# A change to a kernel

A Trainium2 kernel in Tile. Each change is traced through the code before it is run; then its result is given, and at the end why.

## The inputs

The reference program's inputs, by name, type and shape:

~~~text
x: float32 [4, 1024, 256]
ctx_1024: float32 [4, 77, 256]
_lenS2: int32 [4]
L0_attn_ln_w: float32 [256]
L0_attn_ln_b: float32 [256]
L0_attn_Wq: float32 [256, 256]
L0_attn_Wk: float32 [256, 256]
L0_attn_Wv: float32 [256, 512]
L0_attn_conv_q: float32 [256, 4]
L0_attn_conv_k: float32 [256, 4]
L0_attn_conv_v: float32 [512, 4]
L0_attn_Wb: float32 [256, 4]
L0_attn_Wa: float32 [256, 4]
L0_attn_A_log: float32 [4]
L0_attn_dt_bias: float32 [4]
L0_attn_Wg: float32 [256, 512]
L0_attn_norm_w: float32 [128]
L0_attn_Wo: float32 [512, 256]
L0_xattn_Wq: float32 [256, 1024]
L0_xattn_Wk: float32 [256, 1024]
L0_xattn_Wv: float32 [256, 1024]
L0_xattn_Wo: float32 [1024, 256]
L0_xattn_q_norm_w: float32 [64]
L0_xattn_k_norm_w: float32 [64]
L0_ffn_router_w: float32 [8, 256]
L0_ffn_gate_w: float32 [8, 256, 512]
L0_ffn_gate_b: float32 [8, 512]
L0_ffn_up_w: float32 [8, 256, 512]
L0_ffn_up_b: float32 [8, 512]
L0_ffn_down_w: float32 [8, 512, 256]
L0_ffn_down_b: float32 [8, 256]
~~~

## The kernel

This version passes the check below.

~~~python
from contextlib import ExitStack
import numpy as np
import concourse.bass as bass
import concourse.tile as tile
from concourse import mybir
from concourse._compat import with_exitstack
F32 = mybir.dt.float32
I32 = mybir.dt.int32
AF = mybir.ActivationFunctionType
ALU = mybir.AluOpType
AX = mybir.AxisListType
PSUM = bass.MemoryType.PSUM
P = 128
B, T, D = 4, 1024, 256
NS = T // P
KC = D // P
H, HK, HV = 4, 64, 128
DV = H * HV
NCH = (2 * D + DV) // P
NQK = 2 * D // P
KCONV = 4
HALO = KCONV - 1
XH, XD, SC = 16, 64, 77
XC = XH * XD // P
NE, FF = 8, 512
FC = FF // P
EPS = 1e-5
LEVELS = (2, 4, 8, 16, 32, 64)
C_LNW, C_LNB = 0, KC
C_CONV = 2 * KC
C_XQ = C_CONV + NCH * KCONV
C_XK = C_XQ + 1
C_GB = C_XK + 1
C_UB = C_GB + NE * FC
NCOLS = C_UB + NE * FC
R_ALOG, R_DT, R_NW = 0, H, 2 * H
NROWS = 2 * H + HV
K_ID, K_LE, K_GT, K_NGE, K_ONE, K_M1, K_M1T = range(7)
K_LEV = 7
NSQ = K_LEV + len(LEVELS)
N_POS, N_PART, N_HEAD = 0, SC, SC + 1
N_LT = N_HEAD + 2
NNARROW = N_LT + NE * NE
def _consts():
    k = np.arange(P)[:, None]
    c = np.arange(P)[None, :]
    def level(m):
        return (k // m == c // m + 1) & ((c // m) % 2 == 0)
    sq = np.zeros((NSQ, P, P), np.float32)
    sq[K_ID] = k == c
    sq[K_LE] = k <= c
    sq[K_GT] = k > c
    sq[K_NGE] = -1.0 * (c >= k)
    sq[K_ONE] = 1.0
    sq[K_M1] = level(1)
    sq[K_M1T] = level(1).T
    for n, m in enumerate(LEVELS):
        sq[K_LEV + n] = level(m)
    narrow = np.zeros((P, NNARROW), np.float32)
    narrow[:, N_POS : N_POS + SC] = np.arange(SC)
    narrow[:, N_PART] = np.arange(P)
    narrow[:, N_HEAD : N_HEAD + 2] = k // XD == np.arange(2)
    e = np.arange(NE)
    narrow[:, N_LT:] = (e[None, :] < e[:, None]).reshape(-1)
    return np.ascontiguousarray(sq.transpose(1, 0, 2)), narrow
@with_exitstack
def kernel_body(ctx: ExitStack, tc: tile.TileContext, a: dict, out: bass.AP, upto=3):
    nc = tc.nc
    mm = nc.tensor.matmul
    def bc(ap, shape):
        return ap.to_broadcast(shape)
    const = ctx.enter_context(tc.tile_pool(name="const", bufs=1))
    keep = ctx.enter_context(tc.tile_pool(name="keep", bufs=1))
    ps_pool = ctx.enter_context(tc.tile_pool(name="ps", bufs=8, space=PSUM))
    def bank(name):
        return ps_pool.tile([P, 512], F32, tag="bank", name=name)
    sq = const.tile([P, NSQ, P], F32, name="sq")
    nc.sync.dma_start(out=sq, in_=a["consts"])
    nw = const.tile([P, NNARROW], F32, name="nw")
    nc.sync.dma_start(out=nw, in_=a["narrow"])
    cols = const.tile([P, NCOLS], F32, name="cols")
    nc.sync.dma_start(out=cols, in_=a["cols"])
    rows = const.tile([P, NROWS], F32, name="rows")
    nc.sync.dma_start(out=rows, in_=a["rows"])
    ident, le, gt, nge, ones = (sq[:, n, :] for n in (K_ID, K_LE, K_GT, K_NGE, K_ONE))
    nhalf = const.tile([P, 64], F32, name="nhalf")
    nc.gpsimd.memset(nhalf, -0.5)
    xs = []
    for i in range(NS):
        xt = keep.tile([P, B, D], F32, tag=f"xs{i}", name=f"xs{i}")
        nc.sync.dma_start(out=xt, in_=a["x"][:, i * P : (i + 1) * P, :].rearrange("b p d -> p b d"))
        xs.append(xt)
    def rsqrt(pool, src, n, eps, scale, name):
        r = pool.tile([P, n], F32, tag=name, name=name, bufs=4)
        nc.vector.tensor_scalar(r, src, scale, eps, ALU.mult, ALU.add)
        nc.gpsimd.tensor_tensor(r, r, nhalf[:, :n], ALU.pow)
        return r
    def moments(pool, src, name):
        st = pool.tile([P, 6], F32, tag=f"st{name}", name=f"st{name}", bufs=4)
        mv = pool.tile([P, 2], F32, tag=f"mv{name}", name=f"mv{name}", bufs=4)
        nc.vector.bn_stats(st, src)
        nc.vector.bn_aggr(mv, st)
        return mv
    def layernorm(pool, dst, src, name):
        mv = moments(pool, src, name)
        r = rsqrt(pool, mv[:, 1:2], 1, EPS, 1.0, f"rs{name}")
        nc.vector.tensor_scalar(dst, src, mv[:, 0:1], r, ALU.subtract, ALU.mult)
    def dump():
        for i in range(NS):
            nc.sync.dma_start(
                out=out[:, i * P : (i + 1) * P, :].rearrange("b p d -> p b d"), in_=xs[i]
            )
    def interleave(*gens):
        gens = list(gens)
        while gens:
            for g in list(gens):
                if next(g, gens) is gens:
                    gens.remove(g)
    scan_scope, proj_scope = ExitStack(), ExitStack()
    wp = scan_scope.enter_context(tc.tile_pool(name="dw", bufs=1))
    wk = scan_scope.enter_context(tc.tile_pool(name="dwk", bufs=2))
    slab = scan_scope.enter_context(tc.tile_pool(name="dslab", bufs=2))
    pj = proj_scope.enter_context(tc.tile_pool(name="pj", bufs=1, side="right"))
    wqkv = pj.tile([P, KC, NCH * P], F32, name="wqkv")
    wba = pj.tile([P, KC, 2 * H], F32, name="wba")
    off = 0
    for name, n in (("L0_attn_Wq", D), ("L0_attn_Wk", D), ("L0_attn_Wv", DV)):
        nc.scalar.dma_start(
            out=wqkv[:, :, off : off + n], in_=a[name].rearrange("(c p) n -> p c n", p=P)
        )
        off += n
    nc.scalar.dma_start(out=wba, in_=a["wba"].rearrange("(c p) n -> p c n", p=P))
    wg = wp.tile([P, KC, DV], F32, name="wg")
    nc.scalar.dma_start(out=wg, in_=a["L0_attn_Wg"].rearrange("(c p) n -> p c n", p=P))
    wo = wp.tile([P, H, D], F32, name="wo")
    nc.scalar.dma_start(out=wo, in_=a["L0_attn_Wo"].rearrange("(h p) n -> p h n", p=P))
    nega = pj.tile([P, H], F32, name="nega")
    nc.scalar.activation(nega, rows[:, R_ALOG : R_ALOG + H], AF.Exp)
    nc.vector.tensor_scalar(nega, nega, 1e30, -1.0, ALU.min, ALU.mult)
    state = []
    for b in range(B):
        s = wp.tile([P, 2, 2 * HV], F32, tag=f"state{b}", name=f"state{b}")
        nc.gpsimd.memset(s, 0.0)
        state.append(s)
    halo = pj.tile([P, NCH, B, HALO], F32, name="halo")
    nc.gpsimd.memset(halo, 0.0)
    def project(i, made):
        nT = slab.tile([P, KC, B * P], F32, tag="nT", name="nT")
        nrm = []
        for b in range(B):
            n = pj.tile([P, D], F32, tag="nrm", name="nrm", bufs=4)
            layernorm(slab, n, xs[i][:, b, :], "a")
            nrm.append(n)
        for c in range(KC):
            pt = bank("pt")
            for b in range(B):
                nc.tensor.transpose(
                    pt[:, b * P : (b + 1) * P], nrm[b][:, c * P : (c + 1) * P], ident
                )
            yield
            nc.vector.tensor_scalar(
                nT[:, c, :],
                pt,
                cols[:, C_LNW + c : C_LNW + c + 1],
                cols[:, C_LNB + c : C_LNB + c + 1],
                ALU.mult,
                ALU.add,
            )
        pb = bank("pb")
        pba = pb[:, 0 : B * 2 * H].rearrange("p (b n) -> p b n", b=B)
        for b in range(B):
            for kc in range(KC):
                mm(
                    pba[:, b, :],
                    lhsT=nT[:, kc, b * P : (b + 1) * P],
                    rhs=wba[:, kc, :],
                    start=kc == 0,
                    stop=kc == KC - 1,
                )
        yield
        def small(name):
            return slab.tile([P, B, H], F32, tag=name, name=name)
        beta, za, u, s, s2, p, g = (small(n) for n in ("beta", "za", "u", "s", "s2", "p", "g"))
        nc.scalar.activation(beta, pba[:, :, 0:H], AF.Exp, scale=-1.0)
        nc.vector.tensor_tensor(
            za,
            pba[:, :, H : 2 * H],
            bc(rows[:, R_DT : R_DT + H].unsqueeze(1), [P, B, H]),
            ALU.add,
        )
        nc.vector.tensor_scalar_add(beta, beta, 1.0)
        nc.vector.reciprocal(beta, beta)
        nc.vector.scalar_tensor_tensor(u, za, -1.0, za, ALU.mult, ALU.max)
        nc.scalar.activation(u, u, AF.Exp, scale=-1.0)
        nc.vector.tensor_scalar_add(s, u, 2.0)
        nc.vector.reciprocal(s, s)
        nc.vector.tensor_tensor(s, s, u, ALU.mult)
        nc.vector.tensor_tensor(s2, s, s, ALU.mult)
        nc.vector.tensor_scalar_mul(p, s2, 1.0 / 17)
        for k in (15, 13, 11, 9, 7, 5, 3):
            nc.vector.scalar_tensor_tensor(p, p, 1.0 / k, s2, ALU.add, ALU.mult)
        nc.vector.scalar_tensor_tensor(p, p, 1.0, s, ALU.add, ALU.mult)
        nc.vector.tensor_scalar_max(za, za, 0.0)
        nc.vector.scalar_tensor_tensor(g, p, 2.0, za, ALU.mult, ALU.add)
        nc.vector.tensor_tensor(g, g, bc(nega.unsqueeze(1), [P, B, H]), ALU.mult)
        nc.vector.tensor_scalar_max(g, g, -1e30)
        pd = bank("pd")
        for n, m in enumerate((le, gt, ones)):
            mm(
                pd[:, n * B * H : (n + 1) * B * H],
                lhsT=m,
                rhs=g.rearrange("p b h -> p (b h)"),
                start=True,
                stop=True,
            )
        yield
        ex = slab.tile([P, 3, B, H], F32, tag="ex", name="ex")
        nc.scalar.activation(ex.rearrange("p n b h -> p (n b h)"), pd[:, 0 : 3 * B * H], AF.Exp)
        nb, cw, cd = (small(n) for n in ("nb", "cw", "cd"))
        nc.vector.tensor_scalar_mul(nb, beta, -1.0)
        nc.vector.tensor_scalar_mul(cw, ex[:, 0], -1.0)
        nc.vector.tensor_tensor(cd, ex[:, 1], beta, ALU.mult)
        el = slab.tile([P, B, 2], F32, tag="el", name="el")
        whole = ex[:, 2].rearrange("p b (r q) -> p b r q", q=2)
        for par in range(2):
            h0 = par * HK
            nc.vector.tensor_copy(el[h0 : h0 + HK], whole[h0 : h0 + HK, :, :, par])
        chans = []
        for c in range(NCH):
            pp = bank("pp")
            for kc in range(KC):
                mm(
                    pp,
                    lhsT=wqkv[:, kc, c * P : (c + 1) * P],
                    rhs=nT[:, kc, :],
                    start=kc == 0,
                    stop=kc == KC - 1,
                )
            yield
            pre = pj.tile([P, B, HALO + P], F32, tag="pre", name="pre", bufs=3)
            nc.gpsimd.tensor_copy(pre[:, :, 0:HALO], halo[:, c])
            nc.scalar.copy(pre[:, :, HALO:], pp.rearrange("p (b t) -> p b t", b=B))
            nc.gpsimd.tensor_copy(halo[:, c], pre[:, :, P : P + HALO])
            acc = pj.tile([P, B, P], F32, tag="acc", name="acc", bufs=2)
            w0 = C_CONV + c * KCONV
            nc.vector.tensor_scalar_mul(acc, pre[:, :, 0:P], cols[:, w0 : w0 + 1])
            for j in range(1, KCONV):
                nc.vector.scalar_tensor_tensor(
                    acc, pre[:, :, j : j + P], cols[:, w0 + j : w0 + j + 1], acc, ALU.mult, ALU.add
                )
            ch = pj.tile([P, B, P], F32, tag=f"ch{c}", name="ch")
            nc.scalar.activation(ch, acc, AF.Silu)
            chans.append(ch)
        made.update(nT=nT, chans=chans, g=g, ex=ex, nb=nb, cw=cw, cd=cd, el=el)
    def work(name, shape, **kw):
        return wk.tile(shape, F32, tag=name, name=name, **kw)
    def scale(dst, src, by, n):
        nc.gpsimd.tensor_tensor(dst, src, bc(by.unsqueeze(2), [P, H, n]), ALU.mult)
    def prepare(b, made, t):
        g, ex, chans = made["g"], made["ex"], made["chans"]
        pt = bank("ptok")
        for c in range(NQK):
            nc.tensor.transpose(pt[:, c * P : (c + 1) * P], chans[c][:, b, :], ident)
        gm = work("gm", [P, H, P], bufs=1)
        nc.gpsimd.tensor_tensor(
            gm, bc(le.unsqueeze(1), [P, H, P]), bc(g[:, b, :].unsqueeze(2), [P, H, P]), ALU.mult
        )
        yield
        pt3 = pt.rearrange("p (h d) -> p h d", d=HK)
        sqr = work("sqr", [P, 2 * H, HK])
        nc.scalar.activation(sqr, pt3, AF.Square)
        ss = slab.tile([P, 2 * H], F32, tag="ss", name="ss", bufs=4)
        nc.vector.tensor_reduce(ss, sqr, AX.X, ALU.add)
        rr = rsqrt(slab, ss, 2 * H, 1e-6, 1.0, "rr")
        nc.gpsimd.tensor_scalar_mul(rr[:, 0:H], rr[:, 0:H], HK**-0.5)
        pe = bank("pe")
        mm(pe, lhsT=gt, rhs=gm.rearrange("p h t -> p (h t)"), start=True, stop=True)
        ee = work("ee", [P, H, 2, P])
        nc.scalar.activation(ee[:, :, 0, :], pe.rearrange("p (h t) -> p h t", h=H), AF.Exp)
        scale(ee[:, :, 0, :], ee[:, :, 0, :], made["nb"][:, b, :], P)
        nc.gpsimd.tensor_tensor(
            ee[:, :, 1, :], ee[:, :, 0, :], bc(nge.unsqueeze(1), [P, H, P]), ALU.mult
        )
        yield
        qk = work("qk", [P, 2 * H, HK])
        nc.vector.tensor_tensor(qk, pt3, bc(rr.unsqueeze(2), [P, 2 * H, HK]), ALU.mult)
        t["kw"], t["kd"] = work("kw", [P, H, HK], bufs=4), work("kd", [P, H, HK], bufs=4)
        qd = work("qd", [P, H, HK])
        scale(qd, qk[:, :H], ex[:, 0, b, :], HK)
        scale(t["kw"], qk[:, H:], made["cw"][:, b, :], HK)
        scale(t["kd"], qk[:, H:], made["cd"][:, b, :], HK)
        pv = bank("pv")
        for c in range(H):
            nc.tensor.transpose(pv[:, c * P : (c + 1) * P], chans[NQK + c][:, b, :], ident)
        yield
        t["vt"] = work("vt", [P, H, HV], bufs=4)
        nc.scalar.copy(t["vt"].rearrange("p h v -> p (h v)"), pv)
        pq = bank("pq")
        for r in range(2):
            for n, h0 in enumerate((H, 0)):
                nc.tensor.transpose(
                    pq[:, (2 * r + n) * P : (2 * r + n + 1) * P],
                    qk[:, h0 + 2 * r : h0 + 2 * r + 2, :].rearrange("p h d -> p (h d)"),
                    ident,
                )
        yield
        kqT = work("kqT", [P, 2, 2, P])
        nc.scalar.copy(kqT.rearrange("p r n t -> p (r n t)"), pq)
        pqd = bank("pqd")
        for r in range(2):
            nc.tensor.transpose(
                pqd[:, r * P : (r + 1) * P],
                qd[:, 2 * r : 2 * r + 2, :].rearrange("p h d -> p (h d)"),
                ident,
            )
        yield
        t["qdT"] = work("qdT", [P, 2, P], bufs=4)
        nc.scalar.copy(t["qdT"].rearrange("p r t -> p (r t)"), pqd[:, 0 : 2 * P])
        t["bp"] = bp = work("bp", [P, H, 2, P], bufs=4)
        for par in range(2):
            h0 = par * HK
            pk = bank("pk")
            for r in range(2):
                mm(
                    pk[:, r * 2 * P : (r + 1) * 2 * P],
                    lhsT=kqT[h0 : h0 + HK, r, 0, :],
                    rhs=kqT[h0 : h0 + HK, r, :, :].rearrange("p n t -> p (n t)"),
                    start=True,
                    stop=True,
                )
            yield
            nc.vector.tensor_tensor(
                bp.rearrange("p (r q) n t -> p r q (n t)", q=2)[:, :, par, :],
                pk.rearrange("p (r x) -> p r x", r=2),
                ee.rearrange("p (r q) n t -> p r q (n t)", q=2)[:, :, par, :],
                ALU.mult,
            )
    def invert(t):
        bp = t["bp"]
        pw = bank("pw")
        for h in range(H):
            nc.tensor.transpose(pw[:, h * P : (h + 1) * P], bp[:, h, 0, :], ident)
        tr = work("tr", [P, H, P], bufs=4)
        t["tt"] = tt = work("tt", [P, H, P], bufs=4)
        ib = bc(ident.unsqueeze(1), [P, H, P])
        m1, m1t = (bc(sq[:, n, :].unsqueeze(1), [P, H, P]) for n in (K_M1, K_M1T))
        nc.gpsimd.tensor_tensor(tt, bp[:, :, 0, :], m1t, ALU.mult)
        nc.gpsimd.tensor_tensor(tt, tt, ib, ALU.add)
        yield
        nc.vector.tensor_tensor(tr, pw.rearrange("p (h t) -> p h t", h=H), m1, ALU.mult)
        nc.vector.tensor_tensor(tr, tr, ib, ALU.add)
        for n, m in enumerate(LEVELS):
            def half(x, k, m=m):
                return x.rearrange("p h (j k m) -> p h j k m", k=2, m=m)[:, :, :, k, :]
            pl = bank("pl")
            for h in range(H):
                mm(
                    pl[:, h * HK : (h + 1) * HK],
                    lhsT=bp[:, h, 0, :],
                    rhs=half(tr, 0)[:, h],
                    start=True,
                    stop=True,
                )
            p1 = work("p1", [P, H, P], bufs=4)
            nc.gpsimd.memset(half(p1, 1), 0.0)
            yield
            mask = half(sq[:, K_LEV + n : K_LEV + n + 1, :], 0)
            nc.vector.tensor_tensor(
                half(p1, 0),
                pl[:, 0 : H * HK].rearrange("p (h j m) -> p h j m", h=H, m=m),
                bc(mask, [P, H, HK // m, m]),
                ALU.mult,
            )
            pu = bank("pu")
            for h in range(H):
                if m < P // 2:
                    mm(
                        pu[:, h * HK : (h + 1) * HK],
                        lhsT=tt[:, h, :],
                        rhs=half(p1, 0)[:, h],
                        start=True,
                        stop=True,
                    )
                mm(
                    pu[:, (H + h) * HK : (H + h + 1) * HK],
                    lhsT=p1[:, h, :],
                    rhs=half(tt, 1)[:, h],
                    start=True,
                    stop=True,
                )
            yield
            for k, x in ((0, tr), (1, tt)):
                if k == 1 or m < P // 2:
                    nc.vector.tensor_tensor(
                        half(x, k),
                        half(x, k),
                        pu[:, k * H * HK : (k + 1) * H * HK].rearrange(
                            "p (h j m) -> p h j m", h=H, m=m
                        ),
                        ALU.add,
                    )
    def scan(i, b, made, t):
        tt, bp, nT = t["tt"], t["bp"], made["nT"]
        pwt = bank("pwt")
        for h in range(H):
            h0 = (h % 2) * HK
            mm(
                pwt[h0 : h0 + HK, (h // 2) * P : (h // 2 + 1) * P],
                lhsT=t["kw"][:, h, :],
                rhs=tt[:, h, :],
                start=True,
                stop=True,
            )
        yield
        wt = work("wt", [P, 2, P])
        nc.scalar.copy(wt.rearrange("p r t -> p (r t)"), pwt[:, 0 : 2 * P])
        py = bank("py")
        for h in range(H):
            mm(
                py[:, h * HV : (h + 1) * HV],
                lhsT=tt[:, h, :],
                rhs=t["vt"][:, h, :],
                start=h == 0,
                stop=False,
            )
        for r in range(2):
            mm(
                py[:, r * 2 * HV : (r + 1) * 2 * HV],
                lhsT=wt[:, r, :],
                rhs=state[b][:, r, :],
                start=False,
                stop=r == 1,
            )
        yield
        y = work("p1", [P, H, HV], bufs=4)
        nc.vector.tensor_copy(y.rearrange("p h v -> p (h v)"), py)
        po = bank("po")
        for r in range(2):
            mm(
                po[:, r * 2 * HV : (r + 1) * 2 * HV],
                lhsT=t["qdT"][:, r, :],
                rhs=state[b][:, r, :],
                start=r == 0,
                stop=False,
            )
        for h in range(H):
            mm(
                po[:, h * HV : (h + 1) * HV],
                lhsT=bp[:, h, 1, :],
                rhs=y[:, h, :],
                start=False,
                stop=h == H - 1,
            )
        pst = bank("pst")
        for h in range(H):
            h0 = (h % 2) * HK
            mm(
                pst[h0 : h0 + HK, (h // 2) * HV : (h // 2 + 1) * HV],
                lhsT=t["kd"][:, h, :],
                rhs=y[:, h, :],
                start=True,
                stop=True,
            )
        for h in range(H):
            r, q = h // 2, h % 2
            s = state[b][q * HK : (q + 1) * HK, r, q * HV : (q + 1) * HV]
            nc.vector.scalar_tensor_tensor(
                s,
                s,
                made["el"][q * HK : (q + 1) * HK, b, r : r + 1],
                pst[q * HK : (q + 1) * HK, r * HV : (r + 1) * HV],
                ALU.mult,
                ALU.add,
            )
        yield
        po3 = po.rearrange("p (h v) -> p h v", h=H)
        osq = work("sqr", [P, H, HV])
        nc.scalar.activation(osq, po3, AF.Square)
        so = slab.tile([P, H], F32, tag="so", name="so", bufs=4)
        nc.vector.tensor_reduce(so, osq, AX.X, ALU.add)
        ro = rsqrt(slab, so, H, EPS, 1.0 / HV, "ro")
        yield
        pg = bank("pg")
        for kc in range(KC):
            mm(
                pg,
                lhsT=nT[:, kc, b * P : (b + 1) * P],
                rhs=wg[:, kc, :],
                start=kc == 0,
                stop=kc == KC - 1,
            )
        sg = work("sg", [P, H, HV])
        nc.scalar.activation(sg, pg.rearrange("p (h v) -> p h v", h=H), AF.Silu)
        nc.gpsimd.tensor_tensor(
            sg, sg, bc(rows[:, R_NW : R_NW + HV].unsqueeze(1), [P, H, HV]), ALU.mult
        )
        og = work("tr", [P, H, HV], bufs=4)
        nc.vector.tensor_tensor(og, po3, bc(ro.unsqueeze(2), [P, H, HV]), ALU.mult)
        nc.gpsimd.tensor_tensor(og, og, sg, ALU.mult)
        yield
        pot = bank("pot")
        for h in range(H):
            nc.tensor.transpose(pot[:, h * P : (h + 1) * P], og[:, h, :], ident)
        yield
        ot = work("tt", [P, H, P], bufs=4)
        nc.scalar.copy(ot.rearrange("p h t -> p (h t)"), pot)
        px = bank("px")
        for h in range(H):
            mm(px[:, 0:D], lhsT=ot[:, h, :], rhs=wo[:, h, :], start=h == 0, stop=h == H - 1)
        yield
        x1 = work("x1", [P, D])
        nc.vector.scalar_tensor_tensor(x1, xs[i][:, b, :], 2.0, px[:, 0:D], ALU.mult, ALU.add)
        layernorm(slab, xs[i][:, b, :], x1, "b")
    made = [{} for _ in range(NS)]
    interleave(project(0, made[0]))
    for i in range(NS):
        t = [{} for _ in range(B)]
        for b in range(0, B, 2):
            interleave(prepare(b, made[i], t[b]), prepare(b + 1, made[i], t[b + 1]))
        ahead = [project(i + 1, made[i + 1])] if i + 1 < NS else []
        interleave(*ahead, *(invert(t[b]) for b in range(B)))
        interleave(*(scan(i, b, made[i], t[b]) for b in range(B)))
        if i + 2 == NS:
            proj_scope.close()
            xw_scope, xkv_scope = ExitStack(), ExitStack()
            xw = xw_scope.enter_context(tc.tile_pool(name="xw", bufs=1, side="right"))
            xkv = xkv_scope.enter_context(tc.tile_pool(name="xkv", bufs=1, side="right"))
            xwq = xw.tile([P, KC, XH * XD], F32, name="xwq")
            xwo = xw.tile([P, XC, D], F32, name="xwo")
            xwk = xkv.tile([P, KC, XH * XD], F32, name="xwk")
            xwv = xkv.tile([P, KC, XH * XD], F32, name="xwv")
            for w, n in ((xwk, "Wk"), (xwv, "Wv"), (xwq, "Wq"), (xwo, "Wo")):
                nc.sync.dma_start(
                    out=w, in_=a[f"L0_xattn_{n}"].rearrange("(c p) n -> p c n", p=P)
                )
    scan_scope.close()
    if upto == 1:
        xw_scope.close(), xkv_scope.close()
        return dump()
    ew = ctx.enter_context(tc.tile_pool(name="ew", bufs=2))
    def expert_weights(e):
        gw = ew.tile([P, KC, FF], F32, tag="gw", name="gw")
        uw = ew.tile([P, KC, FF], F32, tag="uw", name="uw")
        dw = ew.tile([P, FC, D], F32, tag="dw", name="dw")
        for w, n in ((gw, "gate_w"), (uw, "up_w"), (dw, "down_w")):
            nc.sync.dma_start(out=w, in_=a[f"L0_ffn_{n}"][e].rearrange("(c p) n -> p c n", p=P))
        return gw, uw, dw
    weights = {}
    x_scope = ExitStack()
    xk = x_scope.enter_context(tc.tile_pool(name="xk", bufs=1))
    xp = x_scope.enter_context(tc.tile_pool(name="xp", bufs=2))
    kbd = xk.tile([P, XC, B, 2 * SC], F32, name="kbd")
    nc.gpsimd.memset(kbd, 0.0)
    vs = xk.tile([SC, B, XH * XD], F32, name="vs")
    ctx_scope = ExitStack()
    cp = ctx_scope.enter_context(tc.tile_pool(name="cp", bufs=2))
    cx = cp.tile([SC, B, D], F32, name="cx", bufs=1)
    nc.sync.dma_start(out=cx, in_=a["ctx_1024"].rearrange("b s d -> s b d"))
    leni = cp.tile([P, B], I32, name="leni", bufs=1)
    nc.sync.dma_start(out=leni, in_=a["lens"])
    for e in range(2):
        weights[e] = expert_weights(e)
    lens = xk.tile([P, B], F32, name="lens")
    nc.vector.tensor_copy(lens, leni)
    alive = xk.tile([SC, B], F32, name="alive")
    nc.vector.tensor_scalar(alive, lens[:SC], nw[:SC, N_PART : N_PART + 1], None, ALU.is_gt)
    bias = xk.tile([P, B, SC], F32, name="bias")
    for b in range(B):
        nc.vector.tensor_scalar(
            bias[:, b, :], nw[:, N_POS : N_POS + SC], lens[:, b : b + 1], -1e9, ALU.is_ge, ALU.mult
        )
    wqk = xk.tile([P, 1], F32, name="wqk")
    nc.vector.tensor_tensor(wqk, cols[:, C_XQ : C_XQ + 1], cols[:, C_XK : C_XK + 1], ALU.mult)
    cT = cp.tile([P, KC, B * SC], F32, name="cT", bufs=1)
    for c in range(KC):
        pt = bank("pc")
        for b in range(B):
            nc.tensor.transpose(
                pt[:, b * SC : (b + 1) * SC], cx[:, b, c * P : (c + 1) * P], ident[:SC, :SC]
            )
        nc.vector.tensor_copy(cT[:, c, :], pt[:, 0 : B * SC])
    def context(b):
        def projected(w, j):
            ps = bank("pkv")
            for kc in range(KC):
                mm(
                    ps[:SC, :],
                    lhsT=cT[:, kc, b * SC : (b + 1) * SC],
                    rhs=w[:, kc, j * 512 : (j + 1) * 512],
                    start=kc == 0,
                    stop=kc == KC - 1,
                )
            return ps[:SC, :]
        for j in range(2):
            pv = projected(xwv, j)
            yield
            nc.scalar.copy(vs[:, b, j * 512 : (j + 1) * 512], pv)
        for j in range(2):
            pk = projected(xwk, j)
            yield
            pk3 = pk.rearrange("p (h d) -> p h d", d=XD)
            ksq = cp.tile([SC, XH // 2, XD], F32, tag="ksq", name="ksq")
            nc.scalar.activation(ksq, pk3, AF.Square)
            ks = cp.tile([SC, XH // 2], F32, tag="ks", name="ks")
            nc.vector.tensor_reduce(ks, ksq, AX.X, ALU.add)
            kr = cp.tile([SC, XH // 2], F32, tag="kr", name="kr")
            nc.vector.tensor_scalar(kr, ks, 1.0 / XD, EPS, ALU.mult, ALU.add)
            nc.gpsimd.tensor_tensor(kr, kr, nhalf[:SC, : XH // 2], ALU.pow)
            nc.gpsimd.tensor_scalar_mul(kr, kr, alive[:, b : b + 1])
            kn = cp.tile([SC, XH // 2, XD], F32, tag="kn", name="kn", bufs=4)
            nc.vector.tensor_tensor(kn, pk3, bc(kr.unsqueeze(2), [SC, XH // 2, XD]), ALU.mult)
            yield
            pt = bank("pkt")
            for c in range(4):
                nc.tensor.transpose(
                    pt[:, c * SC : (c + 1) * SC],
                    kn[:, 2 * c : 2 * c + 2, :].rearrange("p h d -> p (h d)"),
                    ident[:SC, :SC],
                )
            yield
            for q in range(2):
                r = slice(q * XD, (q + 1) * XD)
                nc.vector.tensor_scalar_mul(
                    kbd[r, 4 * j : 4 * j + 4, b, q * SC : (q + 1) * SC],
                    pt[r, 0 : 4 * SC].rearrange("p (c s) -> p c s", s=SC),
                    wqk[r],
                )
    interleave(*(context(b) for b in range(B)))
    ctx_scope.close()
    xkv_scope.close()
    xq = x_scope.enter_context(tc.tile_pool(name="xq", bufs=2))
    def queries(i, t):
        xT = xp.tile([P, KC, B * P], F32, tag="xT", name="xT", bufs=1)
        for c in range(KC):
            pt = bank("pxt")
            for b in range(B):
                nc.tensor.transpose(
                    pt[:, b * P : (b + 1) * P], xs[i][:, b, c * P : (c + 1) * P], ident
                )
            yield
            nc.scalar.copy(xT[:, c, :], pt)
        t["qT"] = qT = xq.tile([P, XC, B * P], F32, tag="qT", name="qT")
        pss = bank("pss")
        for c in range(XC):
            pp = bank("pq")
            for kc in range(KC):
                mm(
                    pp,
                    lhsT=xwq[:, kc, c * P : (c + 1) * P],
                    rhs=xT[:, kc, :],
                    start=kc == 0,
                    stop=kc == KC - 1,
                )
            yield
            nc.scalar.copy(qT[:, c, :], pp)
            qsq = xp.tile([P, B * P], F32, tag="qsq", name="qsq")
            nc.scalar.activation(qsq, pp, AF.Square)
            yield
            for b in range(B):
                mm(
                    pss[:, b * XH + 2 * c : b * XH + 2 * c + 2],
                    lhsT=qsq[:, b * P : (b + 1) * P],
                    rhs=nw[:, N_HEAD : N_HEAD + 2],
                    start=True,
                    stop=True,
                )
        ss = xp.tile([P, B, XH], F32, tag="qss", name="qss")
        nc.vector.tensor_copy(ss.rearrange("p b h -> p (b h)"), pss[:, 0 : B * XH])
        t["ss"] = ss
    def attend(i, b, t):
        rq = rsqrt(xp, t["ss"][:, b, :], XH, XD * EPS, 1.0, "rq")
        sc = xq.tile([P, XH, SC], F32, tag="sc", name="sc", bufs=4)
        for c0, n in ((0, 3), (3, 3), (6, 2)):
            ps = bank("psc")
            for c in range(c0, c0 + n):
                mm(
                    ps[:, (c - c0) * 2 * SC : (c - c0 + 1) * 2 * SC],
                    lhsT=t["qT"][:, c, b * P : (b + 1) * P],
                    rhs=kbd[:, c, b, :],
                    start=True,
                    stop=True,
                )
            yield
            nc.vector.tensor_tensor(
                sc[:, 2 * c0 : 2 * (c0 + n), :],
                ps[:, 0 : n * 2 * SC].rearrange("p (h s) -> p h s", s=SC),
                bc(rq[:, 2 * c0 : 2 * (c0 + n)].unsqueeze(2), [P, 2 * n, SC]),
                ALU.mult,
            )
        nc.gpsimd.tensor_tensor(sc, sc, bc(bias[:, b : b + 1, :], [P, XH, SC]), ALU.add)
        yield
        top = xp.tile([P, XH], F32, tag="top", name="top", bufs=4)
        nc.vector.tensor_reduce(top, sc, AX.X, ALU.max)
        nc.vector.tensor_tensor(sc, sc, bc(top.unsqueeze(2), [P, XH, SC]), ALU.subtract)
        nc.scalar.activation(sc, sc, AF.Exp)
        yield
        den = xp.tile([P, XH], F32, tag="den", name="den", bufs=4)
        nc.vector.tensor_reduce(den, sc, AX.X, ALU.add)
        nc.vector.reciprocal(den, den)
        nc.gpsimd.tensor_tensor(sc, sc, bc(den.unsqueeze(2), [P, XH, SC]), ALU.mult)
        yield
        oT = xp.tile([P, XC, P], F32, tag="oT", name="oT", bufs=4)
        for g in range(4):
            pt = bank("pat")
            for h in range(4):
                nc.tensor.transpose(pt[:SC, h * P : (h + 1) * P], sc[:, 4 * g + h, :], ident)
            yield
            aT = xp.tile([SC, 4, P], F32, tag="aT", name="aT", bufs=3)
            if g % 2:
                nc.scalar.copy(aT.rearrange("p h t -> p (h t)"), pt[:SC, :])
            else:
                nc.vector.tensor_copy(aT.rearrange("p h t -> p (h t)"), pt[:SC, :])
            po = bank("pav")
            for h in range(4):
                r = slice((h % 2) * XD, (h % 2 + 1) * XD)
                mm(
                    po[r, (h // 2) * P : (h // 2 + 1) * P],
                    lhsT=vs[:, b, (4 * g + h) * XD : (4 * g + h + 1) * XD],
                    rhs=aT[:, h, :],
                    start=True,
                    stop=True,
                )
            yield
            nc.scalar.copy(oT[:, 2 * g : 2 * g + 2, :].rearrange("p c t -> p (c t)"), po[:, 0 : 2 * P])
        px = bank("pxo")
        for c in range(XC):
            mm(px[:, 0:D], lhsT=oT[:, c, :], rhs=xwo[:, c, :], start=c == 0, stop=c == XC - 1)
        yield
        x2 = xp.tile([P, D], F32, tag="x2", name="x2")
        nc.vector.tensor_tensor(x2, xs[i][:, b, :], px[:, 0:D], ALU.add)
        layernorm(xp, xs[i][:, b, :], x2, "c")
    t = [{} for _ in range(NS)]
    interleave(queries(0, t[0]))
    for i in range(NS):
        ahead = [queries(i + 1, t[i + 1])] if i + 1 < NS else []
        interleave(*ahead, *(attend(i, b, t[i]) for b in range(B)))
    x_scope.close()
    xw_scope.close()
    if upto == 2:
        return dump()
    ek = ctx.enter_context(tc.tile_pool(name="ek", bufs=1))
    ep = ctx.enter_context(tc.tile_pool(name="ep", bufs=2))
    rw = ek.tile([P, KC, NE], F32, name="rw")
    nc.scalar.dma_start(out=rw, in_=a["rwT"].rearrange("(c p) e -> p c e", p=P))
    db = ek.tile([NE, D], F32, name="db")
    nc.scalar.dma_start(out=db, in_=a["L0_ffn_down_b"])
    xTs, pws = [], []
    def route(i):
        xT = ek.tile([P, KC, B * P], F32, tag=f"xT{i}", name="xT3")
        for c in range(KC):
            pt = bank("pet")
            for b in range(B):
                nc.tensor.transpose(
                    pt[:, b * P : (b + 1) * P], xs[i][:, b, c * P : (c + 1) * P], ident
                )
            nc.scalar.copy(xT[:, c, :], pt)
        xTs.append(xT)
        pr = bank("pr")
        lg = pr[:, 0 : B * NE].rearrange("p (b e) -> p b e", b=B)
        for b in range(B):
            for c in range(KC):
                mm(
                    lg[:, b, :],
                    lhsT=xT[:, c, b * P : (b + 1) * P],
                    rhs=rw[:, c, :],
                    start=c == 0,
                    stop=c == KC - 1,
                )
        pw = ek.tile([P, B, NE], F32, tag=f"pw{i}", name="pw")
        red = ep.tile([P, B], F32, tag="red", name="red")
        def over(x):
            return bc(x.unsqueeze(2), [P, B, NE])
        nc.vector.tensor_reduce(red, lg, AX.X, ALU.max)
        nc.vector.tensor_tensor(pw, lg, over(red), ALU.subtract)
        nc.scalar.activation(pw, pw, AF.Exp)
        nc.vector.tensor_reduce(red, pw, AX.X, ALU.add)
        nc.vector.reciprocal(red, red)
        nc.vector.tensor_tensor(pw, pw, over(red), ALU.mult)
        big, same = (ep.tile([P, B, NE, NE], F32, tag=n, name=n) for n in ("big", "same"))
        pj_, pe_ = bc(pw.unsqueeze(2), [P, B, NE, NE]), bc(pw.unsqueeze(3), [P, B, NE, NE])
        lt = nw[:, N_LT : N_LT + NE * NE].rearrange("p (o e j) -> p o e j", o=1, e=NE)
        nc.vector.tensor_tensor(big, pj_, pe_, ALU.is_gt)
        nc.vector.tensor_tensor(same, pj_, pe_, ALU.is_equal)
        nc.vector.tensor_tensor(same, same, bc(lt, [P, B, NE, NE]), ALU.mult)
        nc.vector.tensor_tensor(big, big, same, ALU.add)
        rank = ep.tile([P, B, NE], F32, tag="rank", name="rank")
        nc.vector.tensor_reduce(rank, big, AX.X, ALU.add)
        nc.vector.scalar_tensor_tensor(pw, rank, 1.5, pw, ALU.is_lt, ALU.mult)
        nc.vector.tensor_reduce(red, pw, AX.X, ALU.add)
        nc.vector.tensor_scalar_add(red, red, 1e-9)
        nc.vector.reciprocal(red, red)
        nc.vector.tensor_tensor(pw, pw, over(red), ALU.mult)
        pws.append(pw)
    def output_bias(i):
        pt = bank("ppt")
        for b in range(B):
            mm(
                pt[:NE, b * P : (b + 1) * P],
                lhsT=pws[i][:, b, :],
                rhs=ident,
                start=True,
                stop=True,
            )
        pT = ep.tile([NE, B * P], F32, tag="pT", name="pT")
        nc.scalar.copy(pT, pt[:NE, :])
        for r in range(B // 2):
            px = bank("pdb")
            for j in range(2):
                b = 2 * r + j
                mm(
                    px[:, j * D : (j + 1) * D],
                    lhsT=pT[:, b * P : (b + 1) * P],
                    rhs=db,
                    start=True,
                    stop=True,
                )
            x = xs[i][:, 2 * r : 2 * r + 2, :]
            nc.vector.tensor_tensor(x, x, px.rearrange("p (b d) -> p b d", b=2), ALU.add)
    def hidden(e, i):
        gw, uw, _ = weights[e]
        hT = ep.tile([P, FC, B * P], F32, tag="hT", name="hT")
        for f in range(FC):
            pg, pu = bank("pgt"), bank("pup")
            for ps, w in ((pg, gw), (pu, uw)):
                for c in range(KC):
                    mm(
                        ps,
                        lhsT=w[:, c, f * P : (f + 1) * P],
                        rhs=xTs[i][:, c, :],
                        start=c == 0,
                        stop=c == KC - 1,
                    )
            k = e * FC + f
            sg = ep.tile([P, B * P], F32, tag="sg", name="sge", bufs=3)
            nc.scalar.activation(sg, pg, AF.Silu, bias=cols[:, C_GB + k : C_GB + k + 1])
            nc.vector.scalar_tensor_tensor(
                hT[:, f, :], pu, cols[:, C_UB + k : C_UB + k + 1], sg, ALU.add, ALU.mult
            )
        return hT
    def down(e, i, hT):
        dw = weights[e][2]
        for b in range(B):
            px = bank("pdn")
            for f in range(FC):
                mm(
                    px[:, 0:D],
                    lhsT=hT[:, f, b * P : (b + 1) * P],
                    rhs=dw[:, f, :],
                    start=f == 0,
                    stop=f == FC - 1,
                )
            x = xs[i][:, b, :]
            nc.vector.scalar_tensor_tensor(
                x, px[:, 0:D], pws[i][:, b, e : e + 1], x, ALU.mult, ALU.add
            )
        if e == NE - 1:
            y = ep.tile([P, B, D], F32, tag="y", name="yo")
            for b in range(B):
                layernorm(ep, y[:, b, :], xs[i][:, b, :], "d")
            nc.sync.dma_start(
                out=out[:, i * P : (i + 1) * P, :].rearrange("b p d -> p b d"), in_=y
            )
    last = None
    for e in range(NE):
        if e >= 2:
            weights[e] = expert_weights(e)
        for i in range(NS):
            if e == 0:
                route(i)
            hT = hidden(e, i)
            if e == 0:
                output_bias(i)
            if last:
                down(*last)
            last = (e, i, hT)
    down(*last)
_WHOLE = [
    "x",
    "ctx_1024",
    "L0_attn_Wq",
    "L0_attn_Wk",
    "L0_attn_Wv",
    "L0_attn_Wg",
    "L0_attn_Wo",
    "L0_xattn_Wq",
    "L0_xattn_Wk",
    "L0_xattn_Wv",
    "L0_xattn_Wo",
    "L0_ffn_gate_w",
    "L0_ffn_up_w",
    "L0_ffn_down_w",
    "L0_ffn_down_b",
]
def _laid_out(inputs):
    g = {k: np.asarray(v) for k, v in inputs.items()}
    def columns(v, n):
        return np.asarray(v).reshape(n, P).T
    conv = np.concatenate([g[f"L0_attn_conv_{n}"] for n in "qkv"], axis=0)
    cols = np.concatenate(
        [
            columns(g["L0_attn_ln_w"], KC),
            columns(g["L0_attn_ln_b"], KC),
            conv.reshape(NCH, P, KCONV).transpose(1, 0, 2).reshape(P, NCH * KCONV),
            np.tile(g["L0_xattn_q_norm_w"], P // XD).reshape(P, 1),
            np.tile(g["L0_xattn_k_norm_w"], P // XD).reshape(P, 1),
            columns(g["L0_ffn_gate_b"], NE * FC),
            columns(g["L0_ffn_up_b"], NE * FC),
        ],
        axis=1,
    )
    row = np.concatenate([g["L0_attn_A_log"], g["L0_attn_dt_bias"], g["L0_attn_norm_w"]])
    arrays = {k: g[k] for k in _WHOLE}
    arrays["cols"] = cols
    arrays["rows"] = np.tile(row[None, :], (P, 1))
    arrays["lens"] = np.tile(g["_lenS2"][None, :], (P, 1))
    arrays["wba"] = np.concatenate([g["L0_attn_Wb"], g["L0_attn_Wa"]], axis=1)
    arrays["rwT"] = g["L0_ffn_router_w"].T
    arrays["consts"], arrays["narrow"] = _consts()
    return {f"in_{k}": np.ascontiguousarray(v) for k, v in arrays.items()}
def kernel(**inputs):
    import concourse.bacc as _bacc
    from concourse.bass_utils import run_bass_kernel_spmd as _run
    nc = _bacc.Bacc("TRN2", target_bir_lowering=False, num_devices=1)
    arrays = _laid_out(inputs)
    args = {
        k[3:]: nc.dram_tensor(k, v.shape, mybir.dt.from_np(v.dtype), kind="ExternalInput").ap()
        for k, v in arrays.items()
    }
    out = nc.dram_tensor("out_0", (B, T, D), F32, kind="ExternalOutput").ap()
    with tile.TileContext(nc) as tc:
        kernel_body(tc, args, out)
    r = _run(nc, [arrays], core_ids=[0])
    return r.results[0]["out_0"]
~~~

## The check

Each version is built for the chip and then run in the instruction-level simulator with its race detector on. The run must end, and the outputs must be finite and agree with the reference within bounds. A version can fail by a data race, a semaphore race, a deadlock, NaN or inf, wrong values, a read of memory that it has not written, or a refusal by the build. The simulator fills memory that was never written with NaN and refuses most reads of bytes that still belong to an earlier tile. Tile gives a tile its slot at its first write; tiles of one tag take their slots in the order in which the code first writes them, while other ready work may be reordered; a deadlock over slots is found when the kernel is built.

## Change 1, to the kernel above

~~~diff
--- before.py
+++ after.py
@@ -83,7 +83,7 @@
     rows = const.tile([P, NROWS], F32, name="rows")
     nc.sync.dma_start(out=rows, in_=a["rows"])
     ident, le, gt, nge, ones = (sq[:, n, :] for n in (K_ID, K_LE, K_GT, K_NGE, K_ONE))
-    nhalf = const.tile([P, 64], F32, name="nhalf")
+    nhalf = const.tile([P, XH], F32, name="nhalf")
     nc.gpsimd.memset(nhalf, -0.5)
     xs = []
     for i in range(NS):
@@ -237,7 +237,7 @@
                     stop=kc == KC - 1,
                 )
             yield
-            pre = pj.tile([P, B, HALO + P], F32, tag="pre", name="pre", bufs=3)
+            pre = pj.tile([P, B, HALO + P], F32, tag="pre", name="pre", bufs=2)
             nc.gpsimd.tensor_copy(pre[:, :, 0:HALO], halo[:, c])
             nc.scalar.copy(pre[:, :, HALO:], pp.rearrange("p (b t) -> p b t", b=B))
             nc.gpsimd.tensor_copy(halo[:, c], pre[:, :, P : P + HALO])
@@ -248,7 +248,7 @@
                 nc.vector.scalar_tensor_tensor(
                     acc, pre[:, :, j : j + P], cols[:, w0 + j : w0 + j + 1], acc, ALU.mult, ALU.add
                 )
-            ch = pj.tile([P, B, P], F32, tag=f"ch{c}", name="ch")
+            ch = pj.tile([P, B, P], F32, tag=f"ch{c}", name="ch", bufs=2)
             nc.scalar.activation(ch, acc, AF.Silu)
             chans.append(ch)
         made.update(nT=nT, chans=chans, g=g, ex=ex, nb=nb, cw=cw, cd=cd, el=el)
@@ -261,21 +261,20 @@
         pt = bank("ptok")
         for c in range(NQK):
             nc.tensor.transpose(pt[:, c * P : (c + 1) * P], chans[c][:, b, :], ident)
-        gm = work("gm", [P, H, P], bufs=1)
+        ee = work("ee", [P, H, 2, P])
         nc.gpsimd.tensor_tensor(
-            gm, bc(le.unsqueeze(1), [P, H, P]), bc(g[:, b, :].unsqueeze(2), [P, H, P]), ALU.mult
+            ee[:, :, 1, :], bc(le.unsqueeze(1), [P, H, P]), bc(g[:, b, :].unsqueeze(2), [P, H, P]), ALU.mult
         )
         yield
         pt3 = pt.rearrange("p (h d) -> p h d", d=HK)
-        sqr = work("sqr", [P, 2 * H, HK])
+        sqr = work("sqr", [P, 2 * H, HK], bufs=3)
         nc.scalar.activation(sqr, pt3, AF.Square)
         ss = slab.tile([P, 2 * H], F32, tag="ss", name="ss", bufs=4)
         nc.vector.tensor_reduce(ss, sqr, AX.X, ALU.add)
         rr = rsqrt(slab, ss, 2 * H, 1e-6, 1.0, "rr")
         nc.gpsimd.tensor_scalar_mul(rr[:, 0:H], rr[:, 0:H], HK**-0.5)
         pe = bank("pe")
-        mm(pe, lhsT=gt, rhs=gm.rearrange("p h t -> p (h t)"), start=True, stop=True)
-        ee = work("ee", [P, H, 2, P])
+        mm(pe, lhsT=gt, rhs=ee[:, :, 1, :], start=True, stop=True)
         nc.scalar.activation(ee[:, :, 0, :], pe.rearrange("p (h t) -> p h t", h=H), AF.Exp)
         scale(ee[:, :, 0, :], ee[:, :, 0, :], made["nb"][:, b, :], P)
         nc.gpsimd.tensor_tensor(
@@ -474,7 +473,7 @@
             )
         yield
         po3 = po.rearrange("p (h v) -> p h v", h=H)
-        osq = work("sqr", [P, H, HV])
+        osq = work("sqr", [P, H, HV], bufs=3)
         nc.scalar.activation(osq, po3, AF.Square)
         so = slab.tile([P, H], F32, tag="so", name="so", bufs=4)
         nc.vector.tensor_reduce(so, osq, AX.X, ALU.add)
@@ -489,7 +488,7 @@
                 start=kc == 0,
                 stop=kc == KC - 1,
             )
-        sg = work("sg", [P, H, HV])
+        sg = work("sqr", [P, H, HV], bufs=3)
         nc.scalar.activation(sg, pg.rearrange("p (h v) -> p h v", h=H), AF.Silu)
         nc.gpsimd.tensor_tensor(
             sg, sg, bc(rows[:, R_NW : R_NW + HV].unsqueeze(1), [P, H, HV]), ALU.mult
@@ -512,27 +511,38 @@
         nc.vector.scalar_tensor_tensor(x1, xs[i][:, b, :], 2.0, px[:, 0:D], ALU.mult, ALU.add)
         layernorm(slab, xs[i][:, b, :], x1, "b")
     made = [{} for _ in range(NS)]
+    parts = [[{} for _ in range(B)] for _ in range(NS)]
+    def ready(i, b):
+        while "chans" not in made[i]:
+            yield
+        yield from prepare(b, made[i], parts[i][b])
+    def turn(i, b):
+        if i >= 0:
+            yield from scan(i, b, made[i], parts[i][b])
+        if i + 1 < NS:
+            yield from ready(i + 1, b)
     interleave(project(0, made[0]))
+    interleave(*(ready(0, b) for b in (0, 1)))
     for i in range(NS):
-        t = [{} for _ in range(B)]
-        for b in range(0, B, 2):
-            interleave(prepare(b, made[i], t[b]), prepare(b + 1, made[i], t[b + 1]))
         ahead = [project(i + 1, made[i + 1])] if i + 1 < NS else []
-        interleave(*ahead, *(invert(t[b]) for b in range(B)))
-        interleave(*(scan(i, b, made[i], t[b]) for b in range(B)))
-        if i + 2 == NS:
-            proj_scope.close()
-            xw_scope, xkv_scope = ExitStack(), ExitStack()
-            xw = xw_scope.enter_context(tc.tile_pool(name="xw", bufs=1, side="right"))
-            xkv = xkv_scope.enter_context(tc.tile_pool(name="xkv", bufs=1, side="right"))
-            xwq = xw.tile([P, KC, XH * XD], F32, name="xwq")
-            xwo = xw.tile([P, XC, D], F32, name="xwo")
-            xwk = xkv.tile([P, KC, XH * XD], F32, name="xwk")
-            xwv = xkv.tile([P, KC, XH * XD], F32, name="xwv")
-            for w, n in ((xwk, "Wk"), (xwv, "Wv"), (xwq, "Wq"), (xwo, "Wo")):
-                nc.sync.dma_start(
-                    out=w, in_=a[f"L0_xattn_{n}"].rearrange("(c p) n -> p c n", p=P)
-                )
+        interleave(*(invert(parts[i][b]) for b in (0, 1)), *(turn(i - 1, b) for b in (2, 3)), *ahead)
+        if i + 1 == NS:
+            break
+        interleave(*(invert(parts[i][b]) for b in (2, 3)), *(turn(i, b) for b in (0, 1)))
+    proj_scope.close()
+    xw_scope, xkv_scope = ExitStack(), ExitStack()
+    xw = xw_scope.enter_context(tc.tile_pool(name="xw", bufs=1, side="right"))
+    xkv = xkv_scope.enter_context(tc.tile_pool(name="xkv", bufs=1, side="right"))
+    xwq = xw.tile([P, KC, XH * XD], F32, name="xwq")
+    xwo = xw.tile([P, XC, D], F32, name="xwo")
+    xwk = xkv.tile([P, KC, XH * XD], F32, name="xwk")
+    xwv = xkv.tile([P, KC, XH * XD], F32, name="xwv")
+    for w, n in ((xwk, "Wk"), (xwv, "Wv"), (xwq, "Wq"), (xwo, "Wo")):
+        nc.sync.dma_start(
+            out=w, in_=a[f"L0_xattn_{n}"].rearrange("(c p) n -> p c n", p=P)
+        )
+    interleave(*(invert(parts[i][b]) for b in (2, 3)), *(turn(i, b) for b in (0, 1)))
+    interleave(*(turn(i, b) for b in (2, 3)))
     scan_scope.close()
     if upto == 1:
         xw_scope.close(), xkv_scope.close()
~~~

### Trace

1. The diff, in order.
   - `nhalf` shrinks from 64 to `XH` = 16 columns.
   - `pre` goes from 3 buffers to 2. Each `ch{c}` (8 tags, 2048 B) goes from 1 to 2.
   - `gm` goes away. Its product is written into `ee[:, :, 1, :]`, and the `pe` matmul reads it there.
   - `sqr` goes from 2 buffers to 3, and `sg` in `scan` moves to tag `sqr`.
   - The driver changes: `ready` and `turn` overlap scans of slab i-1 (batches 2, 3) with inverts of slab i, prepares of slab i and `project(i + 1)`.
   - `proj_scope.close()` and the cross-attention weights move after the loop's break. Two interleaves follow them.

2. `nhalf[:, :n]`: the widths used are 1 (layernorm), 8 (`rr`), 4 (`ro`), 8 (`kr`) and 16 (`rq`). All are at most 16, and the memset covers every column.

3. Space during the scan, per partition, rounding each tile to 32 B.
   - const: 6656+576+416+544+64 = 8256.
   - keep: 8·4096 = 32768.
   - dw: 4096+4096+8192 = 16384.
   - dwk: sqr 6144, ee 8192, qk 4096, kw 4096, kd 4096, qd 2048, vt 8192, kqT 4096, qdT 4096, bp 16384, tr 8192, tt 8192, p1 8192, wt 2048, x1 2048 = 90112.
   - dslab: nT 8192, ten smalls 1280, ex 384, el 64, ss and rr 256, so and ro 256, layernorm tiles 768 = 11200.
   - pj: 8192+64+32+384+4096+4224+4096+32768 = 53856.
   - The sum is 212576. The Trainium skill's SBUF page gives about 208 KiB = 212992 usable. It fits by a few hundred bytes, so a refusal over a few more reserved bytes remains a small possibility.

4. `ee` in place of `gm`: is the value in plane 1 lost before `pe` reads it? The order is the gpsimd write to plane 1, `mm(pe, lhsT=gt, rhs=ee[:, :, 1, :])`, the Exp into plane 0, then the write of plane 1 with `nge`. That last write reads plane 0, which comes from `pe`, so it follows the matmul by data as well as by Tile's tracked write-after-read. The moving operand is 4×128 = 512 elements with partitions in dim 0, and `half(tr, 0)[:, h]` is already a many-dimensional operand. Two prepares run at once and `ee` has two slots, so this closes.

5. `sqr`, three uses on three slots. Each tile is written and last read between two yields (`tensor_reduce` for two of them, `og * sg` for the third). Both shapes are 2048 B. At most one is live in code order.

6. The other four-slot tags in a mixed phase.
   - `tt`: two waiting tiles plus two from the new inverts make 4. The `ot` tiles come after `py` has freed two.
   - `tr`: two inverts plus two `og` make 4.
   - `p1`: at most three.
   - `bp`, `vt`, `kw`, `kd`, `qdT`: each `turn` scans its batch before preparing the same batch of the next slab, so 4 hold.
   - PSUM banks: five generators hold at most one across a yield, plus one extra inside a step, 6 of 8.

7. `ch` and the closed scope. In phase i=1, `chans` of slab 1 are still to be read by `ready(1, 2)` while `project(2)` writes new ones; two buffers hold both. At i=7 all prepares have been issued before the break, so no pj tile is read after `proj_scope.close()`. Later scans read `nT` and `el` from the slab pool.

8. What of `nT`, whose pool `slab` has `bufs=2` and did not change? Phase by phase:
   - Before the loop, `project(0)` writes `nT(0)` into slot 0.
   - i=0, first interleave: `project(1)` takes slot 1.
   - i=0, second interleave: `turn(0, 0)` and `turn(0, 1)` read `nT(0)` in `pg`.
   - i=1, first interleave: `turn(0, 2)`, `turn(0, 3)` and `project(2)` together. `nT(2)` needs a slot. `nT(1)` is needed by all scans of slab 1. `nT(0)` is still to be read by `lhsT=nT[:, kc, b * P : (b + 1) * P]` in scans (0,2) and (0,3).

   So the first write of `nT(2)` waits for those `pg` matmuls.

9. Can the scheduler simply let the scans run ahead? Rounds of that interleave:
   - `project(2)`, round 1: `pt` transposes. Round 2: the `nT[:, 0, :]` write, second `pt`. Round 3: the second `nT` write, then `pb = bank("pb")` with `lhsT=nT[:, kc, ...]`.
   - `scan(0, 2)`, round 1: `pwt`; round 2: `py`; round 3: `po`, `pst`; round 4: `osq`, `so`, `ro`; round 5: `pg = bank("pg")`.

   Every bank shares the tag `"bank"`, and tiles of one tag are first written in code order. `pb` (round 3) therefore precedes `pg` (round 5).

10. The chain then closes on itself. `pb`'s first write is a matmul that reads `nT(2)`. `nT(2)` waits for the slot of `nT(0)`. That slot is freed only after the `pg` matmuls of scans (0,2) and (0,3). `pg` cannot take its bank until `pb` has been first written. Free banks do not help, since the obstacle is the order within the tag. Reordering ready work does not help either, because no member of the chain is ready.

11. Would the earlier driver have had this? There, all four scans of slab i-1 were issued before the interleave holding `project(i + 1)`, so `nT(i-1)` had all its readers ahead in code order. The new driver moves two of them behind the write.

12. `el`, also with two slots, has the same overlap: `made["el"]` of slab 0 is read in round 3 of scan (0,2). `project(2)` writes its `el` in round 5, after that read, so it does not need the cycle broken elsewhere.

13. Weighing: `ee`, `sqr`, `ch`, `nhalf` and the moved scope close. The space sum is tight but fits. The `nT` and bank cycle is fixed by code order and buffer counts at i=1 and depends on no timing. The build is expected to find a deadlock over slots before anything runs.

Verdict before the run: it deadlocks (chance of passing: 5 in 100).

### Result

The version deadlocked.

~~~text
DeadlockException: Deadlock detected!
Tile pre_1949 (needed by I-1950, InstTensorCopy from kernel.py::241) is waiting for a slot of tag 'pre' (without tag= or offset=, a tile's tag is its name) of pool 'pj' (bufs=2); all of that tag's slots are held by pre_1835, pre_1883.
Tile nT_1539 (needed by I-1617, InstTensorScalarPtr from kernel.py::161) is waiting for a slot of tag 'nT' (without tag= or offset=, a tile's tag is its name) of pool 'dslab' (bufs=2); all of that tag's slots are held by nT_125, nT_484.
Tile nrm_3938 (needed by I-3946, InstTensorScalarPtr from kernel.py::107) is waiting for a slot of tag 'nrm' (without tag= or offset=, a tile's tag is its name) of pool 'pj' (bufs=4); all of that tag's slots are held by nrm_2739, nrm_2748, nrm_2757, nrm_2766.
Tile mva_5139 (needed by I-5141, InstBNStatsAggregate from kernel.py::102) is waiting for a slot of tag 'mva' (without tag= or offset=, a tile's tag is its name) of pool 'dslab' (bufs=4); all of that tag's slots are held by mva_3940, mva_3949, mva_3958, mva_3967.
Tile p1_1904 (needed by I-1905, InstMemset from kernel.py::364) is waiting for a slot of tag 'p1' (without tag= or offset=, a tile's tag is its name) of pool 'dwk' (bufs=4); all of that tag's slots are held by p1_1696, p1_1705, p1_1814, p1_1823.
Tile sta_6337 (needed by I-6339, InstBNStats from kernel.py::101) is waiting for a slot of tag 'sta' (without tag= or offset=, a tile's tag is its name) of pool 'dslab' (bufs=4); all of that tag's slots are held by sta_5138, sta_5147, sta_5156, sta_5165.
If the tiles on a line above must be live at the same time, raise bufs= for their tag or give some of them another tag.
  line 940, in kernel: with tile.TileContext(nc) as tc:
~~~

## Trying a fix

Steps 8 to 10 found this fault: nT_1539 is nT of slab 2, waiting in pool dslab (bufs=2) on nT_125 and nT_484, slabs 0 and 1. The fault is `*ahead` beside `turn(i - 1, b)`; a third slot needs 4096 B against a few hundred free, so `project` must move after those scans.

~~~diff
--- before.py
+++ after.py
@@ -526,8 +526,8 @@
     for i in range(NS):
         ahead = [project(i + 1, made[i + 1])] if i + 1 < NS else []
-        interleave(*(invert(parts[i][b]) for b in (0, 1)), *(turn(i - 1, b) for b in (2, 3)), *ahead)
+        interleave(*(invert(parts[i][b]) for b in (0, 1)), *(turn(i - 1, b) for b in (2, 3)))
         if i + 1 == NS:
             break
-        interleave(*(invert(parts[i][b]) for b in (2, 3)), *(turn(i, b) for b in (0, 1)))
+        interleave(*(invert(parts[i][b]) for b in (2, 3)), *(turn(i, b) for b in (0, 1)), *ahead)
     proj_scope.close()
     xw_scope, xkv_scope = ExitStack(), ExitStack()
~~~

Every reader of `nT(i-1)` and `el(i-1)` now precedes `project(i + 1)` in code, so two slots hold. `ready(i + 1, b)` yields until `chans` appears, and `project` never waits for it. The mixed phase keeps five generators, at most six banks of eight; `tt`, `tr` and `bp` peak at four. Space is unchanged, with a few hundred bytes spare by the trace's sum. That margin and a numerical fault hidden by the deadlock are the remaining risks; passing is likely. Chance of passing: 89 in 100.

The patched version passed the check.

The run confirms that two `nT` slots suffice once `project(i + 1)` follows the last scans of slab i-1; it was not run on a chip. The patch cures the fault for the check, giving up the projection's overlap with those scans. "`project` must move" is too strong: accumulating in `ch` instead of `acc` would free 4096 B, enough with the few hundred spare for a third `nT` slot.

## Why change 1 failed

Tiles of one tag are first written in code order, so under `"bank"` the `pg` of scans (0,2) and (0,3) stands behind the `pb` of `project(2)`, even where a bank is free; that `pb` reads `nT(2)`, whose slot is freed only by those `pg` matmuls. That follows from the stated slot rule; the message names no bank. The waits on `pre`, `p1`, `nrm`, `mva` and `sta` are likely downstream. The passing kernel issued all four scans of slab 0 before `project(2)`, so two slots sufficed.

On a chip. The build stops while the instructions are being ordered, so no program exists and nothing reaches a chip.

On a chip. The build stops while the instructions are being ordered, so no program exists and nothing reaches a chip.

The trace in hindsight. Steps 8 to 10 decided it, and they hold. The message confirms the two `nT` holders. The bank part rests on the stated order within a tag and is not printed. The sums of step 3 recount to 212576 B with a few hundred bytes spare; a slot deadlock, not a space refusal, was reported, and the patched version, which changes no tile size or buffer count, passed. Step 12's rounds for `el` (read in 3, written in 5) also recount correctly.

To carry over. When a change of order puts a tile's first write ahead, in code order, of the last reads of older tiles of its tag, count that tag's live tiles against its buffers. If they exceed them, check whether those last reads need a shared-tag tile that comes later in code order than one the waiting write feeds.
